# A change to a kernel

A Trainium2 kernel in raw Bass. Each change is traced through the code before it is run; then its result is given, and at the end why.

## The inputs

The reference program's inputs, by name, type and shape:

~~~text
x: float32 [4, 256, 128]
ctx_1024: float32 [4, 256, 128]
L0_attn_Wq: float32 [128, 128]
L0_attn_Wk: float32 [128, 128]
L0_attn_Wv: float32 [128, 128]
L0_attn_Wo: float32 [128, 128]
L0_xattn_W_kv: float32 [128, 256]
L0_xattn_W_q: float32 [128, 128]
L0_xattn_W_proj: float32 [128, 128]
L0_xattn_b_proj: float32 [128]
L0_ffn_gate_w: float32 [128, 8]
L0_ffn_w1: float32 [8, 128, 512]
L0_ffn_b1: float32 [8, 512]
L0_ffn_w2: float32 [8, 512, 128]
L0_ffn_b2: float32 [8, 128]
~~~

## The kernel

This version passes the check below. Parts that the changes do not touch are left out, as marked.

~~~python
from contextlib import ExitStack
import concourse.bass as bass
from concourse import mybir
ALU = mybir.AluOpType
ACT = mybir.ActivationFunctionType
AX_X = mybir.AxisListType.X
F32 = mybir.dt.float32
BF16 = mybir.dt.bfloat16
U32 = mybir.dt.uint32
NB, S, D = 4, 256, 128
P = 128
NT = S // P
NH, HD = 16, 8
NG, GH = 4, 4
NE, TOPK, FF = 8, 2, 512
NC = FF // P
NPART = 3
ROWS = 96
MAXROW = 96
VW = 32
SCALE = float(HD) ** -0.5
EPS = 1e-5
MASKED = -2.0 ** 100
LAG = 12
NJOB = 2 * NB
GRP_UNITS = (3, 4)
def plan():
    extra = {}
    def put(half, *step):
        extra.setdefault(half, []).append(step)
    start = [("ln_stats", 0, 0), ("ln_apply", 0, 0), ("ln_turn", 0, 0), ("ln_stats", 0, 1), ("init_stack", 0, 0),
             ("ln_apply", 0, 1), ("constants", 0, 0), ("qk_self", 0, 0), ("ln_turn", 0, 1), ("stack_write", 0, 0),
             ("ln_stats", 0, 2), ("ln_stats", 0, 3),
             ("stack_read", 0, 0), ("init_v", 0, 0), ("v_self", 0, 0), ("qk_self", 0, 1),
             ("ln_apply", 0, 2), ("ln_apply", 0, 3), ("ln_turn", 0, 2), ("ln_turn", 0, 3), ("init_stack", 0, 1),
             ("stack_write", 0, 1), ("stack_read", 0, 1), ("init_v", 0, 1)]
    for b in (2, 3):
        n = 8 * b - 16
        put(n + 3, "qk_self", 0, b)
        put(n + 7, "init_stack", 0, b)
        put(n + 9, "stack_write", 0, b)
        put(n + 11, "stack_read", 0, b)
        put(n + 13, "init_v", 0, b)
    for b in range(1, NB):
        put(8 * b + 1, "v_self", 0, b)
    for j in range(NJOB):
        s, b = divmod(j, NB)
# ... lines 48 to 52 left out
        put(m + 2, "o_proj", s, b)
        put(m + 2, "ln_stats", s + 1, b)
        put(m + 3, "ln_apply", s + 1, b)
        put(m + 4, "ln_turn", s + 1, b)
        if s == 0:
            put(m - 3, "ctx_turn", 1, b)
# ... lines 59 to 62 left out
            put(m + 5, "q_cross", 1, b)
            put(m + 5, "stack_write", 1, b)
            put(m + 7, "stack_read", 1, b)
        else:
            put(m + 5, "route_mean", 2, b)
# ... lines 68 to 83 left out
        for kind, m in (("scores_max", half), ("scores_exp", half - LAG)):
# ... lines 85 to 93 left out
    order += [(f[0], f[1] % 2, f[1] // 2) for f in ffn]
    uses = {"ln_turn": 1, "qk_self": 2, "v_self": 1, "ctx_turn": 1, "k_cross": 1, "v_cross": 1, "q_cross": 1,
            "max_rows": 1, "o_turn": 2, "o_back": 1, "o_proj": 1, "route": 1}
    count, total, steps = [0, 0], 0, []
# ... lines 98 to 101 left out
        for _ in range(uses.get(kind, 0)):
# ... lines 103 to 114 left out
        steps.append(st)
    return steps, a_unit, b_unit
def a_units_until(job):
    return sum(NG * GRP_UNITS[j // NB] for j in range(job + 1))
def b_units_until(group):
    return sum(GRP_UNITS[n // (NG * NB)] for n in range(group + 1))
def build(nc, x, ctx_in, w_self, w_cross, b_proj, rope, gate_w, w1_biases, w2, out):
    steps, a_total, b_total = plan()
    use = {(st["kind"], st["s"], st["b"]): st["misc"] for st in steps if st["misc"]}
    scratch_q = nc.dram_tensor("scratch_q", [2, NB, NPART, P, S], BF16).ap()
    scratch_k = nc.dram_tensor("scratch_k", [2, NB, NPART, P, S], BF16).ap()
    with ExitStack() as ctx:
        def sb(name, shape, dt=F32):
            return ctx.enter_context(nc.sbuf_tensor(name, shape, dt))
        def sem(name):
            return ctx.enter_context(nc.semaphore(name))
        def sems(name, n=NB):
            return [sem(f"{name}{i}") for i in range(n)]
        res = sb("res", [P, NB, NT, D])
        ctx_tok = sb("ctx_tok", [P, NB, NT, D])
# ... lines 135 to 142 left out
        mask16T = sb("mask16T", [P, GH, P], BF16)
        ones = sb("ones", [P, P])
        neg_half = sb("neg_half", [P, NT])
        euler = sb("euler", [P, NE])
# ... lines 147 to 153 left out
        kc = sb("kc", [P, 2, S])
        parts = sb("parts", [P, NB, 2, NPART, S], BF16)
        stackQ = sb("stackQ", [MAXROW + 2, NB, NH, S], BF16)
        stackK = sb("stackK", [MAXROW + 2, NB, NH, S], BF16)
        V = sb("V", [P, NB, NT, NH, VW])
        negmax = sb("negmax", [P, NB, NH, NT])
        maxT = sb("maxT", [NT * NH, NB, 2, P], BF16)
        E = sb("E", [P, 3, GH, NT, S])
        oT = sb("oT", [P, 2, NG, S])
        rden = sb("rden", [P, 2, NT, NH])
        oN = sb("oN", [P, 2, NT, D])
        oNT = sb("oNT", [P, 2, S])
# ... lines 166 to 169 left out
        NW = 4
        w1s = sb("w1s", [P, NW, FF + NC])
        w2s = sb("w2s", [P, NW, NC, D])
        hid = sb("hid", [P, 2, NC, S])
        psA = ctx.enter_context(nc.psum_tensor("psA", [P, 2, 512], F32))
        psB = ctx.enter_context(nc.psum_tensor("psB", [P, 2, 512], F32))
        psV = ctx.enter_context(nc.psum_tensor("psV", [P, 2, 512], F32))
        psM = ctx.enter_context(nc.psum_tensor("psM", [P, 2, 512], F32))
        x_in, ctx_loaded = sems("x_in"), sem("ctx_loaded")
        wS_in, wC_in, rope_in = sem("wS_in"), sem("wC_in"), sem("rope_in")
        gate_in, bproj_in = sem("gate_in"), sem("bproj_in")
        ident_set, consts, stack_init, v_init = sem("ident_set"), sem("consts"), sems("stack_init"), sem("v_init")
        misc_full, misc_taken = sems("misc_full", 2), sems("misc_taken", 2)
        var_ready, rstd_ready, xn_ready = sem("var_ready"), sem("rstd_ready"), sem("xn_ready")
        parts_self, parts_k, parts_q = sems("parts_self"), sems("parts_k"), sems("parts_q")
        scr_q, scr_k = sems("scr_q"), sems("scr_k")
        q_in, k_in, maxrow_in = sems("q_in"), sems("k_in"), sems("maxrow_in")
        a_full, a_taken = sem("a_full"), sem("a_taken")
        b_full, b_taken = sem("b_full"), sem("b_taken")
        v_full, v_taken = sem("v_full"), sem("v_taken")
        oN_ready = sem("oN_ready")
        probs_ready = sem("probs_ready")
        seqrep, bias_added = sem("seqrep"), sem("bias_added")
        chosen, weights_ready = sem("chosen"), sem("weights_ready")
        b2_in, b2_scaled = sems("b2_in"), sem("b2_scaled")
        w1_in, w2_in, w2_scaled = sems("w1_in", NW), sems("w2_in", NW), sem("w2_scaled")
        up_full, gelu_done, down_done = sem("up_full"), sem("gelu_done"), sem("down_done")
        y_taken = sem("y_taken")
        stored = sem("stored")
        dve_own, pool_own, act_own = sem("dve_own"), sem("pool_own"), sem("act_own")
        block = ctx.enter_context(nc.Block())
        @block.sync
        def _(sp):
            for b in range(NB):
                sp.dma_start(res[:, b], x[b].rearrange("(t p) d -> p t d", p=P)).then_inc(x_in[b], 16)
                if b == 0:
                    sp.dma_start(wS[:, :, :], w_self).then_inc(wS_in, 16)
                    sp.dma_start(rope_sb[:, :, :], rope).then_inc(rope_in, 16)
            sp.dma_start(ctx_tok[:, :, :, :],
                         ctx_in.rearrange("b (t p) d -> p (b t) d", p=P)).then_inc(ctx_loaded, 16)
            sp.dma_start(wC[:, :, :], w_cross).then_inc(wC_in, 16)
            sp.dma_start(gate_sb[:, :], gate_w).then_inc(gate_in, 16)
            sp.dma_start(bproj[:, :], b_proj.partition_broadcast(P)).then_inc(bproj_in, 16)
            def write_parts(s, b, which, scratch, done):
                sp.dma_start(scratch[s, b].rearrange("i p t -> p i t"),
                             parts[:, b, which]).then_inc(done, 16)
            def read_q(s, b):
                sp.wait_ge(scr_q[b], 16 * (s + 1))
                for i in range(NPART):
                    r = i * NPART * HD
                    src = scratch_q[s, b, i]
                    thrice = bass.AP(src.tensor, src.offset, [[0, NPART], [NH * S, HD], [1, NH * S]])
                    sp.dma_start(stackQ[r:r + NPART * HD, b], thrice).then_inc(q_in[b], 16)
            def read_k(s, b):
                sp.wait_ge(scr_k[b], 16 * (s + 1))
                for i in range(NPART):
                    r = i * NPART * HD
                    sp.dma_start(stackK[r:r + NPART * HD, b],
                                 scratch_k[s, b].rearrange("i (d h) t -> (i d) h t", h=NH)).then_inc(k_in[b], 16)
            expert = 0
            for st in steps:
                kind, s, b = st["kind"], st["s"], st["b"]
                if kind == "stack_write" and s == 0:
                    sp.wait_ge(parts_self[b], 1)
                    write_parts(s, b, 1, scratch_k, scr_k[b])
                    write_parts(s, b, 0, scratch_q, scr_q[b])
                if kind == "stack_read" and s == 0:
                    sp.wait_ge(stack_init[b], 2)
                    read_k(s, b)
                    read_q(s, b)
                if kind == "stack_write_k":
                    sp.wait_ge(parts_k[b], 1)
                    write_parts(s, b, 1, scratch_k, scr_k[b])
                if kind == "stack_read_k":
                    sp.wait_ge(b_full, b_units_until(NG * (b + 1) - 1))
                    read_k(s, b)
                if kind == "stack_write" and s == 1:
                    sp.wait_ge(parts_q[b], 1)
                    write_parts(s, b, 0, scratch_q, scr_q[b])
                if kind == "stack_read" and s == 1:
                    read_q(s, b)
                if kind == "max_rows":
                    sp.wait_ge(misc_taken[st["misc"][0][0]], st["misc"][0][1])
                    for i in range(2):
                        sp.dma_start(stackQ[MAXROW + i:MAXROW + i + 1, b].rearrange("o h (t q) -> o (h t) q", t=NT),
                                     maxT[:, b, i, :]).then_inc(maxrow_in[b], 16)
                if kind == "route_pick":
                    sp.wait_ge(chosen, b + 1)
                    for k in range(TOPK):
                        n = b * TOPK + k
                        e = sp.value_load(top_i[0:1, b, k:k + 1], min_val=0, max_val=NE - 1)
                        if n >= NW:
                            sp.wait_ge(down_done, n - NW + 1)
                        sp.dma_start(w1s[:, n % NW, :],
                                     w1_biases[bass.ds(e, 1), 0:P].rearrange("e p f -> p (e f)")).then_inc(w1_in[n % NW], 16)
                        sp.dma_start(w2s[:, n % NW, :, :],
                                     w2[bass.ds(e, 1), 0:FF].rearrange("e (c p) d -> p (e c) d", p=P)).then_inc(w2_in[n % NW], 16)
                        sp.dma_start(b2row[:, b, k, :],
                                     w2[bass.ds(e, 1), FF:FF + 1].rearrange("e o d -> (e o) d")).then_inc(b2_in[b], 16)
                if kind == "moe_out":
                    sp.wait_ge(y_taken, b + 1)
                    sp.dma_start(out[b].rearrange("(t p) d -> p t d", p=P), res[:, b]).then_inc(stored, 16)
            sp.wait_ge(stored, 16 * NB)
        @block.gpsimd
        def _(pool):
            own = [0]
            def then(ins):
                own[0] += 1
                ins.then_inc(pool_own, 1)
                pool.wait_ge(pool_own, own[0])
            def split(src, dst, ready):
                then(pool.tensor_copy(dst[:, :, 0], src))
                then(pool.tensor_tensor(src, src, dst[:, :, 0], ALU.subtract))
                then(pool.tensor_copy(dst[:, :, 1], src))
                pool.tensor_tensor(dst[:, :, 2], src, dst[:, :, 1], ALU.subtract).then_inc(ready, 1)
            def constants():
                pool.memset(ones[:, :], 1.0).then_inc(consts, 1)
                pool.memset(euler[:, :], 2.718281828459045).then_inc(consts, 1)
                then(pool.memset(ident16[:, :], 0.0))
                pool.affine_select(out=ident16[:, :], in_=ident16[:, :], compare_op=ALU.not_equal, fill=1.0, base=0,
                                   pattern=[[-1, P]], channel_multiplier=1).then_inc(consts, 1)
                for m, sign in ((mask16, 1), (mask16T, -1)):
                    then(pool.memset(m[:, :, :], 0.0))
                    pool.affine_select(out=m[:, :, :], in_=m[:, :, :], compare_op=ALU.is_ge, fill=MASKED, base=0,
                                       pattern=[[0, GH], [-sign, P]], channel_multiplier=sign).then_inc(consts, 1)
            then(pool.memset(neg_half[:, :], -0.5))
            then(pool.memset(ident[:, :], 0.0))
            pool.affine_select(out=ident[:, :], in_=ident[:, :], compare_op=ALU.not_equal, fill=1.0, base=0,
                               pattern=[[-1, P]], channel_multiplier=1).then_inc(ident_set, 1)
            def init_v(b):
                then(pool.memset(V[:, b], 0.0))
                pool.memset(V[:, b, :, :, HD:HD + 1], 1.0).then_inc(v_init, 1)
                pool.wait_ge(v_init, b + 1)
            def init_stack(b):
                pool.memset(stackQ[0:ROWS, b].bitcast(F32), 0.0).then_inc(stack_init[b], 1)
                pool.memset(stackK[:, b].bitcast(F32), ONES16).then_inc(stack_init[b], 1)
            def rsqrt_var(n, b):
                pool.wait_ge(var_ready, n + 1)
                then(pool.tensor_scalar(rstd[:, b, :], mv[:, b, :, 1], EPS, None, ALU.add))
                pool.tensor_tensor(rstd[:, b, :], rstd[:, b, :], neg_half[:, :], ALU.pow).then_inc(rstd_ready, 1)
                pool.wait_ge(rstd_ready, n + 1)
            for st in steps:
                kind, s, b, misc, unit = st["kind"], st["s"], st["b"], st["misc"], st["unit"]
                if kind == "ln_stats":
                    rsqrt_var(st["norm"], b)
                if kind == "constants":
                    constants()
                if kind == "init_v":
                    init_v(b)
                if kind == "init_stack":
                    init_stack(b)
                if kind == "qk_self" and b >= 1:
                    for bank, k in misc:
                        pool.wait_ge(misc_taken[bank], k)
                    cs, sn = rot[:, b % 2, 0], rot[:, b % 2, 1]
                    then(pool.tensor_tensor(cs, cs, sn, ALU.add))
                    split(cs, parts[:, b], parts_self[b])
                if kind == "q_cross":
                    if b == 0:
                        pool.wait_ge(bproj_in, 16)
                    pool.wait_ge(xn_ready, NB + b + 1)
# ... lines 331 to 333 left out
                if kind == "k_cross":
                    bank, k = misc[0]
                    pool.wait_ge(misc_taken[bank], k)
                    kk = kc[:, b % 2:b % 2 + 1]
                    split(kk, parts[:, b, 1:2], parts_k[b])
                if kind == "route":
                    bank, k = misc[0]
                    pool.wait_ge(misc_taken[bank], k)
                    pool.tensor_tensor(small[:, b, 1], euler[:, :], small[:, b, 0], ALU.pow).then_inc(probs_ready, 1)
                if kind == "moe_up" and s == 0:
                    pool.wait_ge(weights_ready, b + 1)
                    pool.wait_ge(b2_in[b], 16 * TOPK)
                    for k in range(TOPK):
                        pool.tensor_scalar(b2row[:, b, k], b2row[:, b, k], small[0:1, b, 6, k:k + 1], None,
                                           ALU.mult).then_inc(b2_scaled, 1)
        @block.vector
        def _(dve):
            own = [0]
            def then(ins):
                own[0] += 1
                ins.then_inc(dve_own, 1)
                dve.wait_ge(dve_own, own[0])
            def split(src, dst, ready):
                then(dve.tensor_copy(dst[:, :, 0], src))
                then(dve.tensor_tensor(src, src, dst[:, :, 0], ALU.subtract))
                then(dve.tensor_copy(dst[:, :, 1], src))
                dve.tensor_tensor(dst[:, :, 2], src, dst[:, :, 1], ALU.subtract).then_inc(ready, 1)
            for st in steps:
                kind, s, b, g, misc, unit = st["kind"], st["s"], st["b"], st["g"], st["misc"], st["unit"]
                job = s * NB + b
                if kind == "ln_stats":
                    if s == 0:
                        dve.wait_ge(x_in[b], 16)
                    for t in range(NT):
                        last = dve.bn_stats(stats[:, b, t, :], res[:, b, t, :])
                        if t == NT - 1:
                            then(last)
                    for t in range(NT):
                        last = dve.bn_aggr(mv[:, b, t, :], stats[:, b, t, :])
                    last.then_inc(var_ready, 1)
                if kind == "ln_apply":
                    dve.wait_ge(rstd_ready, st["norm"] + 1)
                    for t in range(NT):
                        last = dve.tensor_scalar(xn[:, b, t, :], res[:, b, t, :], mv[:, b, t, 0:1], rstd[:, b, t:t + 1],
                                                 ALU.subtract, ALU.mult)
                    last.then_inc(xn_ready, 1)
                if kind == "qk_self":
                    if b == 0:
                        dve.wait_ge(rope_in, 16)
                    if b == 3:
                        dve.wait_ge(parts_self[b - 2], 1)
                    for i, (bank, k) in enumerate(misc):
                        dve.wait_ge(misc_full[bank], k)
                        table = rope_sb[:, i:i + 1, :].to_broadcast([P, 2, S])
                        dve.tensor_tensor(rot[:, b % 2, i], psM[:, bank].rearrange("p (a t) -> p a t", a=2), table,
                                          ALU.mult).then_inc(misc_taken[bank], 1)
                    if b == 0:
                        for bank, k in misc:
                            dve.wait_ge(misc_taken[bank], k)
                        cs = rot[:, b % 2, 0]
                        then(dve.tensor_tensor(cs, cs, rot[:, b % 2, 1], ALU.add))
                        split(cs, parts[:, b], parts_self[b])
                if kind == "q_cross":
                    bank, k = misc[0]
                    dve.wait_ge(misc_full[bank], k)
                    qq, dst = rot[:, b % 2, 0, 0], parts[:, b, 0]
                    then(dve.tensor_copy(dst[:, 0], psM[:, bank, 0:S]))
                    dve.tensor_tensor(qq, psM[:, bank, 0:S], dst[:, 0], ALU.subtract).then_inc(misc_taken[bank], 1)
                    dve.wait_ge(misc_taken[bank], k)
                    then(dve.tensor_copy(dst[:, 1], qq))
                    dve.tensor_tensor(dst[:, 2], qq, dst[:, 1], ALU.subtract).then_inc(parts_q[b], 1)
                if kind == "scores_max":
                    u, bank = st["u"], unit % 2
                    dve.wait_ge(a_full, unit + 1)
                    if s == 0 and u == 0:
                        h, nh, t = g * GH, GH, 0
                    elif s == 0:
                        h, nh, t = g * GH + 2 * (u - 1), 2, 1
                    else:
                        h, nh, t = g * GH + 2 * (u % 2), 2, u // 2
                    dve.tensor_reduce(negmax[:, b, h:h + nh, t], psA[:, bank].rearrange("p (h k) -> p h k", h=nh),
                                      AX_X, ALU.max, negate=True).then_inc(a_taken, 1)
                if kind == "max_rows":
                    bank, k = misc[0]
                    dve.wait_ge(misc_full[bank], k)
                    if s == 1:
                        dve.wait_ge(maxrow_in[b], 32)
                    m = psM[0:NT * NH, bank, 0:P]
                    then(dve.tensor_copy(maxT[:, b, 0, :], m))
                    dve.tensor_tensor(maxT[:, b, 1, :], m, maxT[:, b, 0, :], ALU.subtract).then_inc(misc_taken[bank], 1)
                if kind == "o_turn":
                    for t, (bank, k) in enumerate(misc):
                        dve.wait_ge(misc_full[bank], k)
                        o = psM[:, bank].rearrange("p (h c) -> p h c", c=VW)
                        then(dve.reciprocal(rden[:, job % 2, t, :], o[:, :, HD]))
                        r = rden[:, job % 2, t, :].rearrange("p (h o) -> p h o", o=1).to_broadcast([P, NH, HD])
                        dve.tensor_tensor(oN[:, job % 2, t, :].rearrange("p (h c) -> p h c", c=HD), o[:, :, 0:HD], r,
                                          ALU.mult).then_inc(misc_taken[bank], 1)
                if kind == "o_proj":
# ... lines 433 to 471 left out
        def _(act):
            for st in steps:
                kind, s, b, g, misc, unit = st["kind"], st["s"], st["b"], st["g"], st["misc"], st["unit"]
                job = s * NB + b
                if kind == "ln_turn":
                    bank, k = misc[0]
                    act.wait_ge(misc_full[bank], k)
                    if s < 2:
                        act.activation(xnT[:, b, :], psM[:, bank, 0:S], ACT.Copy).then_inc(misc_taken[bank], 1)
                    else:
                        act.activation(xnT[:, b, :], psM[:, bank, 0:S], ACT.Copy,
                                       accum_out=seqsum[:, b, 0:1]).then_inc(misc_taken[bank], 1)
                if kind == "ctx_turn":
                    bank, k = misc[0]
                    act.wait_ge(misc_full[bank], k)
                    act.activation(ctxT[:, b, :], psM[:, bank, 0:S], ACT.Copy).then_inc(misc_taken[bank], 1)
                if kind in ("v_self", "v_cross"):
                    bank, k = misc[0]
                    act.wait_ge(misc_full[bank], k)
                    if kind == "v_self":
                        act.wait_ge(v_init, b + 1)
                    else:
                        act.wait_ge(v_full, NG * (b + 1))
                    act.activation(V[:, b, :, :, 0:HD],
                                   psM[:, bank, 0:S].rearrange("p (t h d) -> p t h d", t=NT, h=NH),
                                   ACT.Copy).then_inc(misc_taken[bank], 1)
                if kind == "k_cross":
                    bank, k = misc[0]
                    act.wait_ge(misc_full[bank], k)
                    if b >= 2:
                        act.wait_ge(parts_k[b - 2], 1)
                    act.activation(kc[:, b % 2], psM[:, bank, 0:S], ACT.Copy).then_inc(misc_taken[bank], 1)
                if kind == "scores_exp":
                    grp = job * NG + g
                    u, bank = st["u"], unit % 2
                    if grp >= 3 and u == 0:
                        act.wait_ge(v_full, grp - 2)
                    act.wait_ge(b_full, unit + 1)
                    if s == 0 and u < 2:
                        dst = E[:, grp % 3, 2 * u:2 * u + 2, 0, :]
                    elif s == 0:
                        dst = E[:, grp % 3, :, 1, P:S]
                    else:
                        dst = E[:, grp % 3, 2 * (u % 2):2 * (u % 2) + 2, u // 2, :]
                    act.activation(dst, psB[:, bank].rearrange("p (h q) -> p h q", h=dst.shape[1]), ACT.Exp,
                                   scale=SCALE).then_inc(b_taken, 1)
                if kind == "values" and st["u"] == 1:
                    grp = job * NG + g
                    act.wait_ge(v_full, grp + 1)
                    if g == 0 and job >= 2:
                        for bank, k in use[("o_turn", *divmod(job - 2, NB))]:
                            act.wait_ge(misc_full[bank], k)
                    act.activation(oT[:, job % 2, g, :], psV[:, grp % 2, 0:S], ACT.Copy).then_inc(v_taken, 1)
                if kind == "o_back":
                    bank, k = misc[0]
                    act.wait_ge(misc_full[bank], k)
                    act.activation(oNT[:, job % 2, :], psM[:, bank, 0:S], ACT.Copy).then_inc(misc_taken[bank], 1)
                if kind == "moe_up":
                    n = b * TOPK + s
                    if n >= 2:
                        act.wait_ge(down_done, n - 1)
                    ps = (psA, psB)[n % 2]
                    act.wait_ge(w1_in[n % NW], 16 * (n // NW + 1))
                    for c in range(NC):
                        if c % 2 == 0:
                            act.wait_ge(up_full, 2 * n + c // 2 + 1)
                        act.activation(hid[:, n % 2, c, :], ps[:, c // 2, (c % 2) * S:(c % 2 + 1) * S], ACT.Gelu,
                                       bias=w1s[:, n % NW, FF + c:FF + c + 1]).then_inc(gelu_done, 1)
        @block.tensor
        def _(pe):
            def misc_free(bank, k):
                if k > 1:
                    pe.wait_ge(misc_taken[bank], k - 1)
            def taken(kind, s, b):
                for bank, k in use[(kind, s, b)]:
                    pe.wait_ge(misc_taken[bank], k)
            def turn(src, bank):
                for t in range(NT):
                    last = pe.transpose(psM[:, bank, t * P:(t + 1) * P], src[:, t, :], ident[:, :])
                return last
            for st in steps:
                kind, s, b, g, misc, unit = st["kind"], st["s"], st["b"], st["g"], st["misc"], st["unit"]
                job = s * NB + b
                for bank, k in misc[:1]:
                    misc_free(bank, k)
                bank, k = misc[0] if misc else (0, 0)
                if kind == "ln_turn":
                    if s == 0 and b == 0:
                        pe.wait_ge(ident_set, 1)
                    pe.wait_ge(xn_ready, st["norm"] + 1)
                    turn(xn[:, b], bank).then_inc(misc_full[bank], 1)
                if kind == "qk_self":
                    if b == 0:
                        pe.wait_ge(wS_in, 16)
                    taken("ln_turn", 0, b)
                    for i, (bank, k) in enumerate(misc):
                        misc_free(bank, k)
                        for a in range(2):
                            last = pe.matmul(psM[:, bank, a * S:(a + 1) * S], wS[:, 2 * i + a, :], xnT[:, b, :],
                                             start=True, stop=True)
                        last.then_inc(misc_full[bank], 1)
                if kind == "v_self":
                    for t in range(NT):
                        last = pe.matmul(psM[:, bank, t * P:(t + 1) * P], xnT[:, b, t * P:(t + 1) * P], wS[:, 4, :],
                                         start=True, stop=True)
                    last.then_inc(misc_full[bank], 1)
                if kind == "ctx_turn":
# ... lines 579 to 581 left out
                if kind == "k_cross":
                    if b == 0:
                        pe.wait_ge(wC_in, 16)
                    taken("ctx_turn", 1, b)
                    pe.matmul(psM[:, bank, 0:S], wC[:, 1, :], ctxT[:, b, :], start=True,
                              stop=True).then_inc(misc_full[bank], 1)
                if kind == "v_cross":
                    for t in range(NT):
                        last = pe.matmul(psM[:, bank, t * P:(t + 1) * P], ctxT[:, b, t * P:(t + 1) * P], wC[:, 2, :],
                                         start=True, stop=True)
                    last.then_inc(misc_full[bank], 1)
                if kind == "q_cross":
                    taken("ln_turn", 1, b)
                    pe.matmul(psM[:, bank, 0:S], wC[:, 0, :], xnT[:, b, :], start=True,
                              stop=True).then_inc(misc_full[bank], 1)
                if kind == "scores_max":
                    u, bank = st["u"], unit % 2
                    if unit == 0:
                        pe.wait_ge(consts, 5)
                    if g == 0 and u == 0:
                        pe.wait_ge(q_in[b], 16 * NPART * (s + 1))
                        pe.wait_ge(k_in[b], 16 * NPART * (s + 1))
                    if unit >= 2:
                        pe.wait_ge(a_taken, unit - 1)
                    if s == 0 and u == 0:
                        heads, t, keys = range(g * GH, (g + 1) * GH), 0, P
                    elif s == 0:
                        heads, t, keys = range(g * GH + 2 * (u - 1), g * GH + 2 * u), 1, S
                    else:
                        heads, t, keys = range(g * GH + 2 * (u % 2), g * GH + 2 * (u % 2) + 2), u // 2, S
                    for i, h in enumerate(heads):
                        last = pe.matmul(psA[:, bank, i * keys:(i + 1) * keys], stackQ[0:ROWS, b, h, t * P:(t + 1) * P],
                                         stackK[0:ROWS, b, h, 0:keys], start=(s == 1 or i == 0), stop=(s == 1),
                                         skip_group_check=True)
                    if s == 0:
                        blocks = psA[:, bank].rearrange("p (h k) -> p h k", h=len(heads))[:, :, keys - P:keys]
                        last = pe.matmul(blocks, ident16[:, :], mask16[:, 0:len(heads), :], start=False, stop=True,
                                         skip_group_check=True)
                    last.then_inc(a_full, 1)
                if kind == "max_rows":
                    pe.wait_ge(a_taken, a_units_until(job))
                    pe.transpose(psM[0:NT * NH, bank, 0:P], negmax[:, b], ident[:, :]).then_inc(misc_full[bank], 1)
                if kind == "scores_exp":
                    u, bank = st["u"], unit % 2
                    if g == 0 and u == 0:
                        pe.wait_ge(maxrow_in[b], 32 * (s + 1))
                    if unit >= 2:
                        pe.wait_ge(b_taken, unit - 1)
                    if s == 0 and u < 2:
                        heads, t, q0 = range(g * GH + 2 * u, g * GH + 2 * u + 2), 0, 0
                    elif s == 0:
# ... lines 633 to 636 left out
                    for i, h in enumerate(heads):
                        last = pe.matmul(psB[:, bank, i * n:(i + 1) * n], stackK[:, b, h, t * P:(t + 1) * P],
                                         stackQ[:, b, h, q0:S], start=(s == 1 or i == 0), stop=(s == 1),
                                         skip_group_check=True)
                    if s == 0:
                        blocks = psB[:, bank].rearrange("p (h q) -> p h q", h=len(heads))[:, :, 0:P]
                        last = pe.matmul(blocks, ident16[:, :], mask16T[:, 0:len(heads), :], start=False, stop=True,
                                         skip_group_check=True)
                    last.then_inc(b_full, 1)
# ... lines 646 to 678 left out
                if kind == "route":
# ... lines 680 to 682 left out
                    pe.matmul(psM[:, bank, 0:NE], xn[:, b, 0, :], gate_sb[:, :], start=True,
                              stop=True).then_inc(misc_full[bank], 1)
                if kind == "moe_up":
                    n = b * TOPK + s
# ... lines 687 to 720 left out
def kernel(x, ctx_1024, L0_attn_Wq, L0_attn_Wk, L0_attn_Wv, L0_attn_Wo, L0_xattn_W_kv, L0_xattn_W_q,
# ... lines 722 to 748 left out
    args = [nc.dram_tensor(k, v.shape, mybir.dt.from_np(v.dtype), kind="ExternalInput").ap() for k, v in arrays.items()]
    out = nc.dram_tensor("out_dram", (NB, S, D), F32, kind="ExternalOutput").ap()
# ... lines 751 to 754 left out
~~~

## The check

Each version is built for the chip and then run in the instruction-level simulator with its race detector on. The run must end, and the outputs must be finite and agree with the reference within bounds. A version can fail by a data race, a semaphore race, a deadlock, NaN or inf, wrong values, a read of memory that it has not written, or a refusal by the build. The simulator fills memory that was never written with NaN and refuses most reads of bytes that still belong to an earlier tile.

## Change 1, to the kernel above

~~~diff
--- before.py
+++ after.py
@@ -23,17 +23,17 @@
 MASKED = -2.0 ** 100
 LAG = 12
 NJOB = 2 * NB
+WARM = 10
 GRP_UNITS = (3, 4)
 def plan():
     extra = {}
     def put(half, *step):
         extra.setdefault(half, []).append(step)
-    start = [("ln_stats", 0, 0), ("ln_apply", 0, 0), ("ln_turn", 0, 0), ("ln_stats", 0, 1), ("init_stack", 0, 0),
-             ("ln_apply", 0, 1), ("constants", 0, 0), ("qk_self", 0, 0), ("ln_turn", 0, 1), ("stack_write", 0, 0),
-             ("ln_stats", 0, 2), ("ln_stats", 0, 3),
-             ("stack_read", 0, 0), ("init_v", 0, 0), ("v_self", 0, 0), ("qk_self", 0, 1),
-             ("ln_apply", 0, 2), ("ln_apply", 0, 3), ("ln_turn", 0, 2), ("ln_turn", 0, 3), ("init_stack", 0, 1),
-             ("stack_write", 0, 1), ("stack_read", 0, 1), ("init_v", 0, 1)]
+    start = [("warm", 0, 0), ("ln_stats", 0, 0), ("ln_apply", 0, 0), ("ln_turn", 0, 0), ("ln_stats", 0, 1),
+             ("ln_stats", 0, 2), ("ln_stats", 0, 3), ("ln_apply", 0, 1), ("init_stack", 0, 0), ("qk_self", 0, 0),
+             ("ln_turn", 0, 1), ("constants", 0, 0), ("stack_write", 0, 0), ("stack_read", 0, 0), ("qk_self", 0, 1),
+             ("init_v", 0, 0), ("ln_apply", 0, 2), ("ln_apply", 0, 3), ("ln_turn", 0, 2), ("ln_turn", 0, 3),
+             ("init_stack", 0, 1), ("stack_write", 0, 1), ("stack_read", 0, 1), ("v_self", 0, 0), ("init_v", 0, 1)]
     for b in (2, 3):
         n = 8 * b - 16
         put(n + 3, "qk_self", 0, b)
@@ -121,8 +121,7 @@
 def build(nc, x, ctx_in, w_self, w_cross, b_proj, rope, gate_w, w1_biases, w2, out):
     steps, a_total, b_total = plan()
     use = {(st["kind"], st["s"], st["b"]): st["misc"] for st in steps if st["misc"]}
-    scratch_q = nc.dram_tensor("scratch_q", [2, NB, NPART, P, S], BF16).ap()
-    scratch_k = nc.dram_tensor("scratch_k", [2, NB, NPART, P, S], BF16).ap()
+    scratch = nc.dram_tensor("scratch", [2, NB, 2, NPART, P, S], BF16).ap()
     with ExitStack() as ctx:
         def sb(name, shape, dt=F32):
             return ctx.enter_context(nc.sbuf_tensor(name, shape, dt))
@@ -178,7 +177,7 @@
         x_in, ctx_loaded = sems("x_in"), sem("ctx_loaded")
         wS_in, wC_in, rope_in = sem("wS_in"), sem("wC_in"), sem("rope_in")
         gate_in, bproj_in = sem("gate_in"), sem("bproj_in")
-        ident_set, consts, stack_init, v_init = sem("ident_set"), sem("consts"), sems("stack_init"), sem("v_init")
+        ones_set, ident_set, consts, stack_init, v_init = sem("ones_set"), sem("ident_set"), sem("consts"), sems("stack_init"), sem("v_init")
         misc_full, misc_taken = sems("misc_full", 2), sems("misc_taken", 2)
         var_ready, rstd_ready, xn_ready = sem("var_ready"), sem("rstd_ready"), sem("xn_ready")
         parts_self, parts_k, parts_q = sems("parts_self"), sems("parts_k"), sems("parts_q")
@@ -210,44 +209,48 @@
             sp.dma_start(wC[:, :, :], w_cross).then_inc(wC_in, 16)
             sp.dma_start(gate_sb[:, :], gate_w).then_inc(gate_in, 16)
             sp.dma_start(bproj[:, :], b_proj.partition_broadcast(P)).then_inc(bproj_in, 16)
-            def write_parts(s, b, which, scratch, done):
-                sp.dma_start(scratch[s, b].rearrange("i p t -> p i t"),
-                             parts[:, b, which]).then_inc(done, 16)
-            def read_q(s, b):
-                sp.wait_ge(scr_q[b], 16 * (s + 1))
-                for i in range(NPART):
-                    r = i * NPART * HD
-                    src = scratch_q[s, b, i]
-                    thrice = bass.AP(src.tensor, src.offset, [[0, NPART], [NH * S, HD], [1, NH * S]])
-                    sp.dma_start(stackQ[r:r + NPART * HD, b], thrice).then_inc(q_in[b], 16)
+            def write_parts(s, b, which, done):
+                sp.dma_start(scratch[s, b, which].rearrange("i p t -> p i t"), parts[:, b, which]).then_inc(done, 16)
+            def write_both(b, i):
+                sp.dma_start(scratch[0, b, :, i].rearrange("w p t -> p w t"), parts[:, b, :, i]).then_inc(scr_q[b], 16)
+            def read_q(s, b, i):
+                r = i * NPART * HD
+                src = scratch[s, b, 0, i]
+                thrice = bass.AP(src.tensor, src.offset, [[0, NPART], [NH * S, HD], [1, NH * S]])
+                sp.dma_start(stackQ[r:r + NPART * HD, b], thrice).then_inc(q_in[b], 16)
             def read_k(s, b):
-                sp.wait_ge(scr_k[b], 16 * (s + 1))
                 for i in range(NPART):
                     r = i * NPART * HD
                     sp.dma_start(stackK[r:r + NPART * HD, b],
-                                 scratch_k[s, b].rearrange("i (d h) t -> (i d) h t", h=NH)).then_inc(k_in[b], 16)
-            expert = 0
+                                 scratch[s, b, 1].rearrange("i (d h) t -> (i d) h t", h=NH)).then_inc(k_in[b], 16)
             for st in steps:
                 kind, s, b = st["kind"], st["s"], st["b"]
                 if kind == "stack_write" and s == 0:
-                    sp.wait_ge(parts_self[b], 1)
-                    write_parts(s, b, 1, scratch_k, scr_k[b])
-                    write_parts(s, b, 0, scratch_q, scr_q[b])
+                    for i in range(NPART):
+                        sp.wait_ge(parts_self[b], i + 1)
+                        write_both(b, i)
                 if kind == "stack_read" and s == 0:
                     sp.wait_ge(stack_init[b], 2)
+                    for i in range(NPART - 1):
+                        sp.wait_ge(scr_q[b], 16 * (i + 1))
+                        read_q(s, b, i)
+                    sp.wait_ge(scr_q[b], 16 * NPART)
                     read_k(s, b)
-                    read_q(s, b)
+                    read_q(s, b, NPART - 1)
                 if kind == "stack_write_k":
-                    sp.wait_ge(parts_k[b], 1)
-                    write_parts(s, b, 1, scratch_k, scr_k[b])
+                    sp.wait_ge(parts_k[b], NPART)
+                    write_parts(s, b, 1, scr_k[b])
                 if kind == "stack_read_k":
                     sp.wait_ge(b_full, b_units_until(NG * (b + 1) - 1))
+                    sp.wait_ge(scr_k[b], 16)
                     read_k(s, b)
                 if kind == "stack_write" and s == 1:
                     sp.wait_ge(parts_q[b], 1)
-                    write_parts(s, b, 0, scratch_q, scr_q[b])
+                    write_parts(s, b, 0, scr_q[b])
                 if kind == "stack_read" and s == 1:
-                    read_q(s, b)
+                    sp.wait_ge(scr_q[b], 16 * (NPART + 1))
+                    for i in range(NPART):
+                        read_q(s, b, i)
                 if kind == "max_rows":
                     sp.wait_ge(misc_taken[st["misc"][0][0]], st["misc"][0][1])
                     for i in range(2):
@@ -278,12 +281,13 @@
                 ins.then_inc(pool_own, 1)
                 pool.wait_ge(pool_own, own[0])
             def split(src, dst, ready):
-                then(pool.tensor_copy(dst[:, :, 0], src))
+                pool.tensor_copy(dst[:, :, 0], src).then_inc(ready, 1)
+                pool.wait_ge(ready, 1)
                 then(pool.tensor_tensor(src, src, dst[:, :, 0], ALU.subtract))
-                then(pool.tensor_copy(dst[:, :, 1], src))
+                pool.tensor_copy(dst[:, :, 1], src).then_inc(ready, 1)
+                pool.wait_ge(ready, 2)
                 pool.tensor_tensor(dst[:, :, 2], src, dst[:, :, 1], ALU.subtract).then_inc(ready, 1)
             def constants():
-                pool.memset(ones[:, :], 1.0).then_inc(consts, 1)
                 pool.memset(euler[:, :], 2.718281828459045).then_inc(consts, 1)
                 then(pool.memset(ident16[:, :], 0.0))
                 pool.affine_select(out=ident16[:, :], in_=ident16[:, :], compare_op=ALU.not_equal, fill=1.0, base=0,
@@ -292,6 +296,7 @@
                     then(pool.memset(m[:, :, :], 0.0))
                     pool.affine_select(out=m[:, :, :], in_=m[:, :, :], compare_op=ALU.is_ge, fill=MASKED, base=0,
                                        pattern=[[0, GH], [-sign, P]], channel_multiplier=sign).then_inc(consts, 1)
+            pool.memset(ones[:, :], 1.0).then_inc(ones_set, 1)
             then(pool.memset(neg_half[:, :], -0.5))
             then(pool.memset(ident[:, :], 0.0))
             pool.affine_select(out=ident[:, :], in_=ident[:, :], compare_op=ALU.not_equal, fill=1.0, base=0,
@@ -318,7 +323,7 @@
                     init_v(b)
                 if kind == "init_stack":
                     init_stack(b)
-                if kind == "qk_self" and b >= 1:
+                if kind == "qk_self" and b >= 2:
                     for bank, k in misc:
                         pool.wait_ge(misc_taken[bank], k)
                     cs, sn = rot[:, b % 2, 0], rot[:, b % 2, 1]
@@ -354,9 +359,11 @@
                 ins.then_inc(dve_own, 1)
                 dve.wait_ge(dve_own, own[0])
             def split(src, dst, ready):
-                then(dve.tensor_copy(dst[:, :, 0], src))
+                dve.tensor_copy(dst[:, :, 0], src).then_inc(ready, 1)
+                dve.wait_ge(ready, 1)
                 then(dve.tensor_tensor(src, src, dst[:, :, 0], ALU.subtract))
-                then(dve.tensor_copy(dst[:, :, 1], src))
+                dve.tensor_copy(dst[:, :, 1], src).then_inc(ready, 1)
+                dve.wait_ge(ready, 2)
                 dve.tensor_tensor(dst[:, :, 2], src, dst[:, :, 1], ALU.subtract).then_inc(ready, 1)
             for st in steps:
                 kind, s, b, g, misc, unit = st["kind"], st["s"], st["b"], st["g"], st["misc"], st["unit"]
@@ -380,14 +387,12 @@
                 if kind == "qk_self":
                     if b == 0:
                         dve.wait_ge(rope_in, 16)
-                    if b == 3:
-                        dve.wait_ge(parts_self[b - 2], 1)
                     for i, (bank, k) in enumerate(misc):
                         dve.wait_ge(misc_full[bank], k)
                         table = rope_sb[:, i:i + 1, :].to_broadcast([P, 2, S])
                         dve.tensor_tensor(rot[:, b % 2, i], psM[:, bank].rearrange("p (a t) -> p a t", a=2), table,
                                           ALU.mult).then_inc(misc_taken[bank], 1)
-                    if b == 0:
+                    if b < 2:
                         for bank, k in misc:
                             dve.wait_ge(misc_taken[bank], k)
                         cs = rot[:, b % 2, 0]
@@ -499,7 +504,7 @@
                     bank, k = misc[0]
                     act.wait_ge(misc_full[bank], k)
                     if b >= 2:
-                        act.wait_ge(parts_k[b - 2], 1)
+                        act.wait_ge(parts_k[b - 2], NPART)
                     act.activation(kc[:, b % 2], psM[:, bank, 0:S], ACT.Copy).then_inc(misc_taken[bank], 1)
                 if kind == "scores_exp":
                     grp = job * NG + g
@@ -555,6 +560,10 @@
                 for bank, k in misc[:1]:
                     misc_free(bank, k)
                 bank, k = misc[0] if misc else (0, 0)
+                if kind == "warm":
+                    pe.wait_ge(ones_set, 1)
+                    for _ in range(WARM):
+                        pe.matmul(psA[:, 0, 0:P], ones[:, :], ones[:, :], start=True, stop=True)
                 if kind == "ln_turn":
                     if s == 0 and b == 0:
                         pe.wait_ge(ident_set, 1)
@@ -597,7 +606,7 @@
                 if kind == "scores_max":
                     u, bank = st["u"], unit % 2
                     if unit == 0:
-                        pe.wait_ge(consts, 5)
+                        pe.wait_ge(consts, 4)
                     if g == 0 and u == 0:
                         pe.wait_ge(q_in[b], 16 * NPART * (s + 1))
                         pe.wait_ge(k_in[b], 16 * NPART * (s + 1))
~~~

### Trace

**Step 1, the hunks in order.**
- `WARM = 10` and the new `start` list: adds a `warm` step and reorders `ln_stats`, `init_stack`, `constants`, `v_self`, `init_v`, `stack_*`.
- One DRAM tensor `scratch [2, NB, 2, NPART, P, S]` replaces `scratch_q` and `scratch_k`.
- New semaphore `ones_set`.
- SP: `write_parts` reindexed, new `write_both`, `read_q` takes `i`, waits leave `read_q`/`read_k`. Semaphores `scr_q`, `scr_k`, `parts_self`, `parts_k`.
- Pool and DVE `split`: `ready` now counts 1, 2, 3.
- `ones` leaves `constants()` and is set up front; `consts` ends at 4.
- Pool takes `qk_self` for b >= 2, DVE for b < 2; the DVE wait at b == 3 goes.
- ACT waits `parts_k[b - 2]` for NPART.
- PE: ten warm matmuls into psA bank 0; `scores_max` waits `consts` 4.

**Step 2, the warm matmuls.** Who writes `ones` first? Pool's `pool.memset(ones[:, :], 1.0).then_inc(ones_set, 1)`, and PE holds `pe.wait_ge(ones_set, 1)`. Operands are F32 [128,128] in SBUF, and the output is 128 fp32 columns of psA bank 0, within one bank. The next psA bank 0 user is `scores_max` unit 0 on PE itself, and the Trainium skill's TensorE page states that matmuls start and complete in program order. Unit 0 begins with `start=True` at `i == 0`, which clears the bank's bits. DVE reads bank 0 only after `a_full` 1, which the warm matmuls do not raise. Closed.

**Step 3, `consts`.** The increments are now `euler` 1, `ident16` 1 and two masks, total 4, matching `pe.wait_ge(consts, 4)`. PE's later uses of `ones` sit behind its own `ones_set` wait. Uses in the omitted lines are not judged.

**Step 4, start order and deadlock.** DVE: stats 0, apply 0, stats 1, 2, 3, apply 1, qk_self 0. Pool: rstd 0 to 3, `init_stack` 0, `constants`, `init_v` 0. Pool's rstd 1 waits `var_ready` 2, which DVE gives after apply 0, and apply 0 needs `rstd_ready` 1, already given. SP at `stack_write` 0 needs `parts_self[0]`, given by DVE in qk_self 0, whose matmuls need `ln_turn` 0 and `wS_in`. Both input loads were issued earlier on SP. `stack_read` 0 needs `stack_init[0]` 2 from Pool, which precedes Pool's `constants`. `v_self` 0 on ACT needs `v_init` 1, and `init_v` 0 now stands earlier in Pool's list. No cycle shows. The bank numbering is made in partly omitted lines of `plan`.

**Step 5, the `split` counts.** For b = 0 on DVE: the copy raises `parts_self[0]` to 1, DVE waits 1; the subtraction is held by `then`; the second copy makes 2, DVE waits 2; the last subtraction makes 3. Each increment is ordered behind the previous one by DVE's own waits, so SP's `sp.wait_ge(parts_self[b], i + 1)` can be met only by part i. `parts_k` reaches 3 and its readers wait for NPART. Since `parts_k[b]` is used once, the absolute counts 1 and 2 in Pool's `split` are also right.

**Step 6, the removed wait at b == 3.** It guarded `rot[:, 1]` against Pool's work on b = 1. DVE now does b = 1 itself: its last reader of `cs` is the final subtraction, in DVE's strict FIFO. The b = 3 write to `rot[:, 1]` follows on DVE, many instructions later, with intervening `dve_own` and `misc_full` waits. Pool's b = 2 and b = 3 use different halves. No new cross-engine access lacks its wait here.

**Step 7, `scratch` shapes.** `scratch[0, b, :, i]` is [2, P, S], viewed as p w t; `parts[:, b, :, i]` is [P, 2, S]. They match, with dim 0 as partitions. `scratch[s, b, 0, i]` is 128 × 256 contiguous; the AP `[[0, 3], [4096, 8], [1, 4096]]` covers 24 rows of 4096, matching `stackQ[r:r + 24, b]`. `scratch[s, b, 1]` as (i d) h t is 24 × 16 × 256. All fit.

**Step 8, `scr_q` in pass 0.** For b = 0, `stack_write` issues three DMAs:
- i = 0, after `parts_self[0]` 1, `scr_q[0]` += 16
- i = 1, after 2, `scr_q[0]` += 16
- i = 2, after 3, `scr_q[0]` += 16

Between them SP waits only for DVE's counts, never for `scr_q`. All three may be in flight on one semaphore when `stack_read` begins:

`sp.wait_ge(scr_q[b], 16 * (i + 1))`
`read_q(s, b, i)`

Does `scr_q[0]` >= 16 mean that write 0 landed? Three writes offer 48 single increments. With ten engines finished on write 0 and six finished on write 1, the count is 16 while part of write 0 is still on its way. The Trainium skill's DMA page states exactly this: when two DMAs in flight share a semaphore, a wait for 16·(k+1) can pass before DMA k has fully landed, because completions are not FIFO. The same holds for 32 at i = 1, where write 2 can fill the count.

**Step 9, could something else order those writes?** The gap between write 0 and write 1 is a DVE subtraction and a copy; that is timing, not order. SP's `stack_init` wait concerns Pool. Nothing on `scr_q[0]` is awaited before write 2 is issued. The first two waits can therefore be met by different increments, and `read_q(0, 0, 0)` can read `scratch[0, 0, 0, 0]` while it is being written. The DRAM conflict is a consequence of the ambiguous wait.

**Step 10, the remaining `scr` waits.** `sp.wait_ge(scr_q[b], 16 * NPART)` takes the full 48, so `read_k` and the last `read_q` are sound. In pass 1 the count becomes 64 = 16 * (NPART + 1) from a single DMA issued after 48 was seen. `scr_k[b]` gets one DMA and one wait for 16. `q_in` and `k_in` are awaited only at full multiples of 48. In contrast with the two partial waits, all of these are unambiguous.

**Step 11, weighing.** The warm matmuls, the moved constants, the split counts and the new layout hold on the printed lines. The fault is the partial wait on `scr_q[b]` at 16 and 32 with up to three unordered DMAs incrementing it, first met at b = 0 in `stack_read`. A detector that examines which increments can meet a wait should object at that wait. A report as a DRAM data race on `scratch` is the second possibility, since the read it guards is unordered too. Values in the simulator would probably be right, so the forecast is a semaphore race.

Verdict before the run: it fails with a semaphore race (chance of passing: 12 in 100).

### Result

The version failed with a semaphore race.

~~~text
SemaphoreRace: SP (I-70) waits for semaphore $137 scr_q0 >= 16, which can be met by SP (I-63) (incremented it to 16) and also by SP (I-67) (incremented it to 48): on hardware the wait may pass after either.
~~~

## Trying a fix

Step 8 found this: `scr_q0` >= 16, awaited by I-70, can be met by I-63, which counted to 16, or I-67, which counted to 48. Each part's write needs its own semaphore; waiting for all 48 first would undo the part-by-part reads.

~~~diff
--- before.py
+++ after.py
@@ -183,4 +183,5 @@
         parts_self, parts_k, parts_q = sems("parts_self"), sems("parts_k"), sems("parts_q")
         scr_q, scr_k = sems("scr_q"), sems("scr_k")
+        scr_part = [sems(f"scr_part{b}_", NPART) for b in range(NB)]
         q_in, k_in, maxrow_in = sems("q_in"), sems("k_in"), sems("maxrow_in")
         a_full, a_taken = sem("a_full"), sem("a_taken")
@@ -213,5 +214,6 @@
                 sp.dma_start(scratch[s, b, which].rearrange("i p t -> p i t"), parts[:, b, which]).then_inc(done, 16)
             def write_both(b, i):
-                sp.dma_start(scratch[0, b, :, i].rearrange("w p t -> p w t"), parts[:, b, :, i]).then_inc(scr_q[b], 16)
+                sp.dma_start(scratch[0, b, :, i].rearrange("w p t -> p w t"),
+                             parts[:, b, :, i]).then_inc(scr_part[b][i], 16)
             def read_q(s, b, i):
                 r = i * NPART * HD
@@ -233,7 +235,7 @@
                     sp.wait_ge(stack_init[b], 2)
                     for i in range(NPART - 1):
-                        sp.wait_ge(scr_q[b], 16 * (i + 1))
+                        sp.wait_ge(scr_part[b][i], 16)
                         read_q(s, b, i)
-                    sp.wait_ge(scr_q[b], 16 * NPART)
+                    sp.wait_ge(scr_part[b][NPART - 1], 16)
                     read_k(s, b)
                     read_q(s, b, NPART - 1)
@@ -249,5 +251,5 @@
                     write_parts(s, b, 0, scr_q[b])
                 if kind == "stack_read" and s == 1:
-                    sp.wait_ge(scr_q[b], 16 * (NPART + 1))
+                    sp.wait_ge(scr_q[b], 16)
                     for i in range(NPART):
                         read_q(s, b, i)
~~~

Each `scr_part` semaphore gets one DMA and one wait for 16, so no other write can meet it. `read_k` still follows all three waits. `scr_q[b]` now counts only the pass 1 write, hence 16. Twelve semaphores are added; the message's $137 and the printed list put the last near 203, below 256. A later fault, hidden by this first one, is the main remaining risk, since several lines are left out. Chance of passing: 82 in 100.

The patched version passed the check.

The pass confirms the cause: with each `scr_part` semaphore raised by one write and awaited at 16, the ambiguity is gone, and no later fault showed; the patched version was not run on a chip. The patch cures the fault, keeps the part-by-part reads and costs twelve semaphores. "Each part's write needs its own semaphore" is too strong: waiting for each write before issuing the next would also do, with less overlap.

## Why change 1 failed

The deciding rule, on the Trainium skill's DMA page, is that when two DMAs in flight share a semaphore, a wait for 16·(k+1) can pass before DMA k has fully landed; its advice is one semaphore per in-flight slot, not one per stream. A later DMA's increment on a shared semaphore, if the wait does not count it, is safe only when it is ordered after the wait or after the increments that the wait counted; here the second and third writes were ordered after neither.

Before the change, `scr_q[b]` had one pass-0 write, awaited at 16 before the pass-1 write was issued.

A chip could be harmed: `read_q` could fetch stale `scratch` bytes (not run).

The trace in hindsight. The forecast was right. Step 8 decided it, and step 9 ruled out other ordering. The message confirms the wait at 16; the wait at 32 is not named in it.

Step 4 is false in one remark, "`init_v` 0 now stands earlier in Pool's list": counting Pool's work in `start`, it is seventh before and after the change. Its conclusion about `v_self` is unaffected.

Step 3 left later uses of `ones` open, and step 4 left the bank numbering open, because lines are left out. The patched version keeps both, so the check found no fault there. Step 11's "Values in the simulator would probably be right" is a guess that no run tested.

To carry over. When one DMA per semaphore is split into several that share it, check that for each wait on part of the count, every DMA that the wait does not count is ordered after the wait or after the increments that the wait counts; otherwise give each in-flight DMA its own semaphore, or wait for the full count.
